# A change to a kernel

A Trainium2 kernel in raw Bass. Each change is traced through the code before it is run; then its result is given, and at the end why.

## The inputs

From the reference program:

~~~python
kernel_name = 'mk_vit_tower_d4_tok_img768_r4_ed808c'
~~~

The reference program's inputs, by name, type and shape:

~~~text
x: float32 [32, 3, 96, 96]
L0_tok_g1: float32 [36, 768]
L0_tok_W: float32 [192, 768]
L0_tok_b: float32 [192]
L0_tok_g2: float32 [36, 192]
L0_attn_w_qkv: float32 [192, 2304]
L0_attn_scale: float32 [12]
L0_attn_w_out: float32 [768, 192]
L0_attn_b_out: float32 [192]
L0_ffn_w_fc_sh: float32 [192, 192]
L0_ffn_w_proj_sh: float32 [192, 192]
L0_ffn_w1: float32 [8, 192, 192]
L0_ffn_w2: float32 [8, 192, 192]
L0_ffn_router_w: float32 [8, 192]
L0_ffn_balance_bias: float32 [8]
L1_attn_w_qkv: float32 [192, 576]
L1_attn_w_proj: float32 [192, 192]
L1_attn_b_proj: float32 [192]
L1_ffn_in_weight: float32 [768, 192]
L1_ffn_in_bias: float32 [768]
L1_ffn_out_weight: float32 [768, 192]
L2_attn_W_attn: float32 [192, 576]
L2_attn_b_attn: float32 [576]
L2_attn_W_proj: float32 [192, 192]
L2_attn_b_proj: float32 [192]
L2_ffn_gumbel_weights: float32 [3]
L2_ffn_n1l_g: float32 [192]
L2_ffn_n1l_b: float32 [192]
L2_ffn_n1s_g: float32 [192]
L2_ffn_n1s_b: float32 [192]
L2_ffn_w_qkv: float32 [192, 576]
L2_ffn_w_proj: float32 [192, 192]
L2_ffn_b_proj: float32 [192]
L2_ffn_n2l_g: float32 [192]
L2_ffn_n2l_b: float32 [192]
L2_ffn_n2s_g: float32 [192]
L2_ffn_n2s_b: float32 [192]
L2_ffn_w_fc1: float32 [192, 768]
L2_ffn_b_fc1: float32 [768]
L2_ffn_w_fc2: float32 [768, 192]
L2_ffn_b_fc2: float32 [192]
L3_attn_in_proj_w: float32 [16, 768, 192]
L3_attn_conv_w: float32 [16, 384, 1, 4]
L3_attn_conv_b: float32 [16, 384]
L3_attn_x_proj_w: float32 [16, 80, 384]
L3_attn_dt_proj_w: float32 [16, 384, 48]
L3_attn_dt_proj_b: float32 [16, 384]
L3_attn_A_log: float32 [16, 384, 16]
L3_attn_D: float32 [16, 384]
L3_attn_out_proj_w: float32 [16, 192, 384]
L3_attn_norm_w: float32 [16, 192]
L3_attn_final_norm_w: float32 [192]
L3_ffn_enc_w: float32 [192, 64]
L3_ffn_enc_b: float32 [64]
L3_ffn_sw_w: float32 [64, 8]
L3_ffn_sw_b: float32 [8]
L3_ffn_w1: float32 [8, 192, 64]
L3_ffn_b1: float32 [8, 64]
L3_ffn_w2: float32 [8, 64, 192]
L3_ffn_b2: float32 [8, 192]
~~~

## The kernel

This version passes the check below. Parts that the changes do not touch are left out, as marked.

~~~python
from contextlib import ExitStack
import numpy as np
import concourse.bass as bass
from concourse import mybir
F32 = mybir.dt.float32
BF16 = mybir.dt.bfloat16
ALU = mybir.AluOpType
ACT = mybir.ActivationFunctionType
AX = mybir.AxisListType
B = 32
N = 36
C = 192
T = B * N
CP = 96
KC = C // CP
IMG = 3
TW = IMG * N
NT = -(-B // IMG)
TP = NT * TW
CH = 384
NCH = T // CH
HALF = T // 2
Q4 = T // 4
# ... lines 24 to 29 left out
DI = 384
JC = DI // 128
ST = 16
DR = 48
# ... lines 34 to 36 left out
        self.sem = nc.alloc_semaphore(name)
        self.base = 0
        self.total = 0
    def at(self, n):
        return n + self.base
# ... lines 42 to 51 left out
def after_first(n):
    return not isinstance(n, int) or n > 0
def bc(ap, shape):
    return ap.broadcast_to(shape)
def build(nc, a, out):
    ctx = ExitStack()
    sig = {}
    def S(name):
        if name not in sig:
            sig[name] = Signal(nc, name)
        return sig[name]
    def sb(stack, name, shape, dt=F32):
        return stack.enter_context(nc.sbuf_tensor(name, shape, dt))
    with ctx:
        h = sb(ctx, "h", [CP, KC, TP])
        xn = sb(ctx, "xn", [CP, KC, TP])
        ones_mean = sb(ctx, "ones_mean", [128, 128])
        ident = sb(ctx, "ident", [128, 128])
        ident_bf = sb(ctx, "ident_bf", [TW, TW], BF16)
        eps = sb(ctx, "eps", [128, 2])
        ones_row = sb(ctx, "ones_row", [1, 128])
        ps = ctx.enter_context(nc.psum_tensor("ps", [128, 8, 512], F32))
        def loaded(group):
            return S("loaded_" + group)
        NB = T // 128
# ... lines 77 to 454 left out
        def project(group, src, weight, bias, dst, res, width=CH):
# ... lines 456 to 504 left out
        def patch_embedding():
            with ExitStack() as st:
# ... lines 507 to 520 left out
                squared, gained, summed, ms_made, root, inv = (S("tok_squared"), S("tok_gained"), S("tok_summed"),
                                                              S("tok_ms"), S("tok_root"), S("tok_inv"))
                embedded, y_done, y_squared, y_gained = S("tok_embedded"), S("tok_y"), S("tok_y_squared"), S("tok_y_gained")
                with nc.Block() as block:
# ... lines 525 to 532 left out
                    def _(act):
# ... lines 534 to 537 left out
                        act.activation(s1[:, :], ps[:CP, 6, :B], ACT.Sqrt, bias=eps[:CP, 1:2],
                                       scale=C / (N * 768.0)).then_inc(root.sem, 1)
# ... lines 540 to 542 left out
                        act.activation(s2[:, :], ps[:CP, 7, :B], ACT.Sqrt, bias=eps[:CP, 1:2],
                                       scale=1.0 / N).then_inc(root.sem, 1)
# ... lines 545 to 632 left out
        def route(name, group, top_n, logits, balance, comb_t):
            tiles = T // 128
            pad = 8 - top_n
            with ExitStack() as st:
# ... lines 637 to 643 left out
                made, scored, stepped, combined, turned = (S("route_logits"), S("route_scored"), S("route_stepped"),
# ... lines 645 to 715 left out
        def l0_ffn():
            with ExitStack() as st:
# ... lines 718 to 725 left out
                hid = sb(st, "moe_hid", [CP, 2, KC, CH])
# ... lines 727 to 739 left out
                hidden, relued, shared_out, weighted, summed, added = (
                    S("moe_hidden"), S("moe_relued"), S("moe_rc_made"), S("moe_weighted"), S("moe_summed"), S("moe_added"))
                with nc.Block() as block:
                    @block.tensor
                    def _(pe):
                        pe.wait_ge(loaded("moe").sem, loaded("moe").total)
                        def first(c, e):
# ... lines 747 to 817 left out
        def gelu_mlp(group, x, chunks, width, variants, bias1, bias2, res, dst, hs):
            hidden, gelued, summed, added, partly = (S("mlp_hidden"), S("mlp_gelued"), S("mlp_summed"), S("mlp_added"),
# ... lines 820 to 824 left out
            with nc.Block() as block:
                @block.tensor
                def _(pe):
                    pe.wait_ge(loaded(group).sem, loaded(group).total)
                    def chunk(c):
                        cols = bass.ds(c * width + col0, width)
# ... lines 831 to 867 left out
                def _(dve):
                    def chunk(c):
                        dve.wait_ge(summed.sem, summed.at(c + 1))
                        cols = bass.ds(c * width + col0, width)
# ... lines 872 to 991 left out
        def l3_ffn():
            R = 64
            with ExitStack() as st:
# ... lines 995 to 1006 left out
                hid = sb(st, "f3_hid", [128, 4, CH])
# ... lines 1008 to 1014 left out
                with nc.Block() as block:
# ... lines 1016 to 1024 left out
                    def _(act):
                        act.wait_ge(encoded.sem, encoded.at(1))
                        act.activation(enc[:, :].rearrange("p (c t) -> p c t", c=NCH), ps[:R, 0:NCH, :CH], ACT.Identity,
                                       bias=be[:, 0:1])
# ... lines 1029 to 1035 left out
                hidden, gelued, weighted, summed, added = (S("f3_hidden"), S("f3_gelued"), S("f3_weighted"),
                                                           S("f3_summed"), S("f3_added"))
                picks = pick[:, :, :].rearrange("p (c e) r -> p c (e r)", e=2)
                with nc.Block() as block:
                    @block.tensor
                    def _(pe):
                        def chunk(c):
                            cols = bass.ds(c * CH, CH)
# ... lines 1044 to 1065 left out
                    def _(act):
                        def chunk(c):
                            for m in range(4):
# ... lines 1069 to 1072 left out
                                act.activation(g[:, m, :], ps[:, m % 2, :CH], ACT.Gelu,
                                               bias=b1[:, m:m + 1]).then_inc(gelued.sem, 1)
# ... lines 1075 to 1078 left out
                    def _(dve):
                        def chunk(c):
                            if after_first(c):
                                dve.wait_ge(summed.sem, summed.at(c))
                            for m in range(4):
                                dve.wait_ge(gelued.sem, gelued.at(4 * c + m + 1))
                                dve.tensor_tensor(hid[:, m, :], g[:, m, :], ps[:, 2 + m % 2, :CH],
# ... lines 1086 to 1088 left out
                            dve.tensor_tensor(hc, hc, ps[:CP, 4:6, :CH], ALU.add).then_inc(added.sem, 1)
                        chunk(0)
                        with dve.Fori(1, NCH) as c:
                            chunk(c)
        def l3_mamba():
            SP = 2 * ST
# ... lines 1095 to 1110 stand in the diff
                w_next = sb(st, "m_w_next", [128, JC, ST + 1 + C])
# ... lines 1112 to 1119 stand in the diff
                w1p = sb(st, "m_w1p", [128, JC, Q4])
                yz = w1p
                u = sb(st, "m_u_t", [128, 2, JC, Q4])
                ndt = sb(st, "m_ndt", [128, 2, JC, Q4])
                dtu = sb(st, "m_dtu", [128, 2, JC, Q4])
                zs = sb(st, "m_zs", [128, 2, JC, Q4])
                proj = sb(st, "m_proj", [PR, 2, Q4])
# ... lines 1127 to 1133 stand in the diff
                u_made, conv0, conv, u_ready = S("m_u_made"), S("m_conv0"), S("m_conv"), S("m_u_ready")
# ... lines 1135 to 1141 stand in the diff
                def cols(q):
                    return slice(q * Q4, (q + 1) * Q4)
                def images(ap):
                    return ap.rearrange("p (b t) -> p b t", t=N)
                def wide(bank):
                    return ps[:, bank:bank + 2, :].rearrange("p b c -> p (b c)")[:, :JQ]
                def pieces(bank):
                    flat = wide(bank)
                    for j, lo, hi, first in ((0, 0, Q4, True), (1, Q4, 512, False), (1, 512, 2 * Q4, True),
                                             (2, 2 * Q4, JQ, False)):
                        yield j, flat[:, lo:hi], slice(lo - j * Q4, hi - j * Q4), first
                def started(Q):
                    return not (isinstance(Q, int) and Q < 0)
                class Norm:
                    @staticmethod
# ... lines 1157 to 1209 stand in the diff
                        if after_first(4 * R):
                            dve.wait_ge(sp_dve.sem, sp_dve.at(4 * R))
                        dve.wait_ge(u_made.sem, u_made.at(R + 1))
                        for j in range(JC):
                            last = dve.tensor_scalar(cv[:, j, :], wide(WB)[:, j * Q4:(j + 1) * Q4], w_mid[:, j, TAP + 3:TAP + 4],
                                                     w_mid[:, j, TAP + 4:TAP + 5], ALU.mult, ALU.add)
                        last.then_inc(conv0.sem, 1)
                    @staticmethod
                    def tap(dve, R, s):
                        if s == 1:
                            dve.wait_ge(conv0.sem, conv0.at(R + 1))
                        else:
                            dve.wait_ge(conv.sem, conv.at(3 * R + s - 1))
                        for j in range(JC):
                            o = images(cv[:, j, :])[:, :, s:]
                            last = dve.scalar_tensor_tensor(o, images(wide(WB)[:, j * Q4:(j + 1) * Q4])[:, :, :N - s],
# ... lines 1226 to 1246 stand in the diff
                        last.then_inc(proj_made.sem, 1)
                    @staticmethod
                    def copy_proj(act, P, q):
                        act.wait_ge(proj_made.sem, proj_made.at(P + 1))
# ... lines 1251 to 1256 stand in the diff
                        pe.wait_ge(proj_copied.sem, proj_copied.at(P + 1))
                        for j, o, t, first in pieces(WB):
                            last = pe.matmul(o, w_dt[:, j * 128:(j + 1) * 128], proj[:DR, q % 2, t], start=first, stop=True,
# ... lines 1260 to 1275 stand in the diff
                        act.activation(w1p[:, :, :], eu[:, :, :], ACT.Identity, bias=1.0).then_inc(sp_act.sem, 1)
                    @staticmethod
                    def softplus_log(act, P):
                        act.wait_ge(sp_dve.sem, sp_dve.at(4 * P + 1))
                        act.activation(w1p[:, :, :], w1p[:, :, :], ACT.Ln).then_inc(sp_act.sem, 1)
                    @staticmethod
                    def rest(dve, P):
                        dve.wait_ge(sp_act.sem, sp_act.at(5 * P + 4))
                        dve.scalar_tensor_tensor(eu[:, :, :], w1p[:, :, :], 1.0, eu[:, :, :], ALU.subtract,
                                                 ALU.subtract).then_inc(sp_dve.sem, 1)
                    @staticmethod
                    def relu_and_log(dve, P):
                        dve.wait_ge(sp_act.sem, sp_act.at(5 * P + 5))
                        dve.scalar_tensor_tensor(cv[:, :, :], cv[:, :, :], 0.0, w1p[:, :, :], ALU.max,
                                                 ALU.add).then_inc(sp_dve.sem, 1)
                    @staticmethod
                    def minus_dt(dve, P, q):
                        dve.wait_ge(sp_dve.sem, sp_dve.at(4 * P + 2))
                        if after_first(P - 1):
                            dve.wait_ge(decayed.sem, decayed.at(ST * (P - 1)))
# ... lines 1296 to 1304 left out
                    def spread_rows(sp, P, q):
# ... lines 1306 to 1311 left out
                        if P >= 2:
                            sp.wait_ge(driven_pool.sem, driven_pool.at(NDP * (P - 1)))
                            sp.wait_ge(driven_dve.sem, driven_dve.at(NDD * (P - 1)))
                        sp.dma_start(bcs[:, q % 2, 0:ST, :], bc(bc_rows[q % 2, 0:ST, :].unsqueeze(0), [128, ST, Q4])
                                     ).then_inc(b_spread.sem, 16)
                        if P >= 2:
                            sp.wait_ge(read_out.sem, read_out.at(ST * (P - 1)))
                        sp.dma_start(bcs[:, q % 2, ST:SP, :], bc(bc_rows[q % 2, ST:SP, :].unsqueeze(0), [128, ST, Q4])
                                     ).then_inc(c_spread.sem, 16)
                def set_a(act, l, Q):
                    act.wait_ge(w_scan.sem, w_scan.at(16 * (l + 1)))
                    if after_first(Q):
                        act.wait_ge(decayed.sem, decayed.at(ST * Q))
                    act.activation(a_pos[:, :, :], w_next[:, :, :ST], ACT.Exp).then_inc(a_set.sem, 1)
                def set_d(act, l, Q):
                    if after_first(Q):
                        act.wait_ge(y_summed.sem, y_summed.at(ST * (Q - 1) + 1))
# ... lines 1329 to 1331 left out
                def set_w(act, l, Q):
                    if after_first(Q):
                        act.wait_ge(out_made.sem, out_made.at(Q))
                    act.activation(w_now[:, :, :], w_next[:, :, ST + 1:], ACT.Copy).then_inc(w_set.sem, 1)
                def decays(act, Q, q, n, l):
                    if n == 0:
                        act.wait_ge(sp_dve.sem, sp_dve.at(4 * Q + 3))
                        act.wait_ge(a_set.sem, a_set.at(l + 1))
                    if after_first(ST * Q + n - 1):
                        act.wait_ge(scanned.sem, scanned.at(ST * Q + n - 1))
                    for j in range(JC):
                        d = images(wide(DECAY + 2 * (n % 2))[:, j * Q4:(j + 1) * Q4])
# ... lines 1344 to 1356 stand in the diff
                    pool.wait_ge(b_spread.sem, b_spread.at(16 * (Q + 1)))
                    if after_first(ST * (Q - 1) + n + 1):
                        pool.wait_ge(y_summed.sem, y_summed.at(ST * (Q - 1) + n + 1))
                    pool.tensor_tensor(hid[:, n, :, :], dtu[:, q % 2, :, :], bc(bcs[:, q % 2, n:n + 1, :], [128, JC, Q4]),
                                       ALU.mult).then_inc(driven_pool.sem, 1)
                def scan(dve, Q, q, n):
                    dve.wait_ge(decayed.sem, decayed.at(ST * Q + n + 1))
                    if n in DRIVE_DVE:
                        dve.wait_ge(driven_dve.sem, driven_dve.at(NDD * Q + DRIVE_DVE.index(n) + 1))
                    else:
                        dve.wait_ge(driven_pool.sem, driven_pool.at(NDP * Q + DRIVE_POOL.index(n) + 1))
                    v = hid[:, n, :, :].rearrange("p j t -> p (j t)")
                    dve.tensor_tensor_scan(v, wide(DECAY + 2 * (n % 2)), v, 0.0, ALU.mult, ALU.add).then_inc(scanned.sem, 1)
                def read(pool, Q, q, n):
                    pool.wait_ge(scanned.sem, scanned.at(ST * Q + n + 1))
                    if n == 0:
                        pool.wait_ge(c_spread.sem, c_spread.at(16 * (Q + 1)))
                    pool.tensor_tensor(hid[:, n, :, :], hid[:, n, :, :], bc(bcs[:, q % 2, ST + n:ST + n + 1, :], [128, JC, Q4]),
                                       ALU.mult).then_inc(read_out.sem, 1)
                def skip_y(pe, Q, q, l):
                    pe.wait_ge(u_ready.sem, u_ready.at(Q + 1))
                    pe.wait_ge(d_set.sem, d_set.at(l + 1))
                    if after_first(Q):
                        pe.wait_ge(gated.sem, gated.at(Q))
                    for j, o, t, first in pieces(YB):
                        pe.matmul(o, diag_d[:, j, :], u[:, q % 2, j, t], start=first, stop=False, skip_group_check=True)
                def sum_y(pe, Q, q, n):
                    pe.wait_ge(read_out.sem, read_out.at(ST * Q + n + 1))
                    v = hid[:, n, :, :].rearrange("p j t -> p (j t)")
                    for lo, hi in ((0, 512), (512, JQ)):
                        last = pe.matmul(wide(YB)[:, lo:hi], ident[:, :], v[:, lo:hi], start=False, stop=n == ST - 1,
                                         skip_group_check=True)
                    last.then_inc(y_summed.sem, 1)
                def gate(dve, Q, q):
                    dve.wait_ge(y_summed.sem, y_summed.at(ST * (Q + 1)))
                    dve.wait_ge(z_ready.sem, z_ready.at(Q + 1))
                    if after_first(Q):
                        dve.wait_ge(out_made.sem, out_made.at(Q))
                    dve.tensor_tensor(yz[:, :, :], zs[:, q % 2, :, :], wide(YB).rearrange("p (j t) -> p j t", j=JC),
                                      ALU.mult).then_inc(gated.sem, 1)
                def out_proj(pe, Q, l, more):
                    pe.wait_ge(gated.sem, gated.at(Q + 1))
# ... lines 1399 to 1404 stand in the diff
                                             start=j == 0, stop=j == JC - 1)
                    last.then_inc(out_made.sem, 1)
                def add_out(dve, Q, q):
                    dve.wait_ge(out_made.sem, out_made.at(Q + 1))
                    dve.tensor_tensor(x[:, :, cols(q)], x[:, :, cols(q)], ps[:CP, WB:WB + 2, :Q4], ALU.add).then_inc(added.sem, 1)
                with nc.Block() as block:
                    @block.sync
# ... lines 1412 to 1419 stand in the diff
                            sp.dma_start(w_mid[:, :, :], a["m_w_mid"][l]).then_inc(w_mid_got.sem, 16)
                            sp.dma_start(w_dt[:, :], a["m_w_dt"][l]).then_inc(w_mid_got.sem, 16)
                        def scan_weights(l):
                            if l:
                                sp.wait_ge(a_set.sem, a_set.at(l))
                                sp.wait_ge(d_set.sem, d_set.at(l))
                                sp.wait_ge(w_set.sem, w_set.at(l))
                            sp.dma_start(w_next[:, :, :], a["m_w_scan"][l]).then_inc(w_scan.sem, 16)
                        def layer(l, last):
                            Q = 4 * l
                            Prepare.spread_rows(sp, Q + 1, 1)
                            if not last:
                                scan_weights(l + 1)
                            Prepare.spread_rows(sp, Q + 2, 2)
                            if not last:
                                in_weights(l + 1)
# ... lines 1436 to 1445 stand in the diff
                            layer(l, l == LAYERS - 1)
                    @block.gpsimd
                    def _(pool):
                        def layer(l, last):
                            for q in range(4):
# ... lines 1451 to 1465 stand in the diff
                        layer(0, False)
                        with pool.Fori(1, LAYERS - 1) as l:
                            layer(l, False)
                        layer(LAYERS - 1, True)
                        for n in range(ST - LAG, ST):
                            read(pool, QUARTERS - 1, 3, n)
                    @block.tensor
                    def _(pe):
                        def layer(l, last):
                            for q in range(4):
                                Q, P, p = 4 * l + q, 4 * l + q + 1, (q + 1) % 4
                                before = started(Q - 1)
                                more = not (last and q == 3)
# ... lines 1479 to 1519 stand in the diff
                        layer(LAYERS - 1, True)
                        for n in range(13, ST):
                            sum_y(pe, QUARTERS - 1, 3, n)
                        out_proj(pe, QUARTERS - 1, LAYERS - 1, False)
                    @block.scalar
                    def _(act):
                        def layer(l, last):
                            for q in range(4):
                                Q, P, p = 4 * l + q, 4 * l + q + 1, (q + 1) % 4
                                more = not (last and q == 3)
                                norm = not (last and q >= 2)
                                if q == 0:
                                    set_a(act, l, Q)
                                decays(act, Q, q, 0, l)
# ... lines 1534 to 1574 stand in the diff
                        layer(LAYERS - 1, True)
                    @block.vector
                    def _(dve):
                        def layer(l, last):
                            for q in range(4):
                                Q, P, p = 4 * l + q, 4 * l + q + 1, (q + 1) % 4
                                before = started(Q - 1)
# ... lines 1582 to 1608 stand in the diff
                            Norm.scale(dve, R, R, 0)
                            Prepare.tap0(dve, R, 0)
                            for s in range(1, 4):
                                Prepare.tap(dve, R, s)
                            if R == 0:
                                Prepare.rest(dve, 0)
# ... lines 1615 to 1620 stand in the diff
                        layer(LAYERS - 1, True)
                        gate(dve, QUARTERS - 1, 3)
                        add_out(dve, QUARTERS - 1, 3)
            with ExitStack() as st:
                fw = sb(st, "final_w", [CP, KC])
                sq = sb(st, "fin_sq", [CP, KC, T])
                std = sb(st, "fin_std", [CP, T])
                fsq, fms, fstd, finv = S("fin_squared"), S("fin_ms"), S("fin_std_made"), S("fin_steps")
                with nc.Block() as block:
                    @block.sync
                    def _(sp):
                        sp.dma_start(fw[:, :], a["final_w"]).then_inc(loaded("final").counted(16), 16)
                    @block.scalar
                    def _(act):
                        act.activation(sq[:, :, :], xn[:, :, :T], ACT.Square).then_inc(fsq.sem, 1)
                        act.wait_ge(fms.sem, fms.at(1))
                        act.activation(std[:, :].rearrange("p (c t) -> p c t", c=NCH), ps[:CP, 0:NCH, :CH], ACT.Sqrt,
                                       bias=eps[:CP, 0:1]).then_inc(fstd.sem, 1)
# ... lines 1639 to 1688 left out
def layouts(i):
# ... lines 1690 to 1752 left out
    proj = i["L3_attn_x_proj_w"].transpose(0, 2, 1)
# ... lines 1754 to 1779 left out
~~~

## The check

Each version is built for the chip and then run in the instruction-level simulator with its race detector on. The run must end, and the outputs must be finite and agree with the reference within bounds. A version can fail by a data race, a semaphore race, a deadlock, NaN or inf, wrong values, a read of memory that it has not written, or a refusal by the build. The simulator fills memory that was never written with NaN and refuses most reads of bytes that still belong to an earlier tile. The race detector takes semaphore waits and drains, with what follows from them, as order. Queue order serves between TensorE's matmuls and transposes, except in the row-tile case below; on another engine it does not order a compute instruction's write after an earlier compute instruction's read, whatever the distance. It also counts as data races, when nothing orders them, two engines on one PSUM bank and 32-partition quadrant, reads included; two matmuls from different row tiles of one tiling mode into one bank and quadrant; and two Pool instructions in which different Q7 cores both read or both write the same 16 partitions, the cores being counted from each operand's start partition. A wait on an engine's compute instruction covers its earlier compute instructions. Most reads of SBUF or PSUM bytes last written under another tensor's name are refused, padding included.

## Change 1, to the kernel above

~~~diff
--- before.py
+++ after.py
@@ -1095,16 +1095,19 @@
             PR = DR + SP
             TAP = PR
             JQ = JC * Q4
-            DRIVE_DVE = (1, 2, 3, 10, 11)
+            DRIVE_DVE = (0, 1, 4, 9, 10, 11, 15)
+            ROW_BANK = {0: 1, 1: 0, 9: 1, 10: 1, 11: 1, 15: 0}
+            ROWS = tuple(ROW_BANK)
             DRIVE_POOL = tuple(n for n in range(ST) if n not in DRIVE_DVE)
             NDD, NDP = len(DRIVE_DVE), len(DRIVE_POOL)
-            LEAD, LAG = 3, 2
+            LEAD, LAG = 4, 1
             DECAY, YB, WB = 0, 4, 6
             QUARTERS = 4 * LAYERS
             x = xn
             layer_norm(h, xn, "ln8")
             with ExitStack() as st:
-                w_in = sb(st, "m_w_in", [CP, KC, 2 * DI])
+                w_in = sb(st, "m_w_in", [CP, KC, DI])
+                w_gate = sb(st, "m_w_gate", [CP, KC, DI])
                 w_norm = sb(st, "m_w_norm", [CP, LAYERS, KC])
                 w_mid = sb(st, "m_w_mid", [128, JC, PR + 6])
                 w_dt = sb(st, "m_w_dt", [DR, DI])
@@ -1112,8 +1115,7 @@
                 w_now = sb(st, "m_w_now", [128, JC, C])
                 diag_d = sb(st, "m_diag_d", [128, JC, 128])
                 a_pos = sb(st, "m_a_pos", [128, JC, ST])
-                rs = sb(st, "m_rs", [CP, Q4])
-                hn = sb(st, "m_hn", [CP, KC, Q4])
+                hn = sb(st, "m_hn", [CP, 2, KC, Q4])
                 sq = hn
                 cv = sb(st, "m_cv", [128, JC, Q4])
                 eu = sb(st, "m_eu", [128, JC, Q4])
@@ -1127,7 +1129,8 @@
                 bcs = sb(st, "m_bcs", [128, 2, 2 * ST, Q4])
                 hid = sb(st, "m_hid", [128, ST, JC, Q4])
                 bc_rows = nc.dram_tensor("bc_rows", [2, SP, Q4], F32, kind="Internal").ap()
-                w_in_got, w_mid_got, w_norm_got = S("m_w_in_got"), S("m_w_mid_got"), S("m_w_norm_got")
+                w_in_got, w_gate_got, w_mid_got, w_norm_got = (S("m_w_in_got"), S("m_w_gate_got"), S("m_w_mid_got"),
+                                                              S("m_w_norm_got"))
                 w_scan, w_set, a_set, d_set = S("m_w_scan"), S("m_w_set"), S("m_a_set"), S("m_d_set")
                 cleared = S("m_cleared")
                 squared, ms, rstd, normed = S("m_squared"), S("m_ms"), S("m_rstd"), S("m_normed")
@@ -1135,7 +1138,7 @@
                 z_made, z_ready = S("m_z_made"), S("m_z_ready")
                 proj_made, proj_copied, dt_made, sp_act, sp_dve = (S("m_proj_made"), S("m_proj_copied"), S("m_dt_made"),
                                                                    S("m_softplus_act"), S("m_softplus_dve"))
-                bc_out, b_spread, c_spread = S("m_bc_out"), S("m_b_spread"), S("m_c_spread")
+                bc_out, b_spread, c_spread, b_row = S("m_bc_out"), S("m_b_spread"), S("m_c_spread"), S("m_b_row")
                 decayed, driven_dve, driven_pool, scanned, read_out, y_summed = (
                     S("m_decayed"), S("m_driven_dve"), S("m_driven_pool"), S("m_scanned"), S("m_read_out"), S("m_y_summed"))
                 gated, out_made, added = S("m_gated"), S("m_out_made"), S("m_added")
@@ -1157,53 +1160,55 @@
                     def square(act, R, q):
                         if after_first(R - 3):
                             act.wait_ge(added.sem, added.at(R - 3))
-                        if after_first(R):
-                            act.wait_ge(z_made.sem, z_made.at(R))
-                        act.activation(sq[:, :, :], x[:, :, cols(q)], ACT.Square).then_inc(squared.sem, 1)
-                    @staticmethod
-                    def mean(pe, R):
+                        if after_first(R - 1):
+                            act.wait_ge(z_made.sem, z_made.at(R - 1))
+                        act.activation(sq[:, q % 2, :, :], x[:, :, cols(q)], ACT.Square).then_inc(squared.sem, 1)
+                    @staticmethod
+                    def mean(pe, R, q):
                         pe.wait_ge(squared.sem, squared.at(R + 1))
                         if after_first(R):
                             pe.wait_ge(sp_act.sem, sp_act.at(5 * (R - 1) + 1))
                         if after_first(R - 2):
                             pe.wait_ge(added.sem, added.at(R - 2))
                         for k in range(KC):
-                            last = pe.matmul(ps[:CP, WB, :Q4], ones_mean[:CP, :CP], sq[:, k, :], start=k == 0, stop=k == KC - 1)
+                            last = pe.matmul(ps[:CP, WB, :Q4], ones_mean[:CP, :CP], sq[:, q % 2, k, :], start=k == 0, stop=k == KC - 1)
                         last.then_inc(ms.sem, 1)
                     @staticmethod
-                    def log(act, R):
+                    def log(act, R, q):
                         act.wait_ge(ms.sem, ms.at(R + 1))
-                        act.activation(rs[:, :], ps[:CP, WB, :Q4], ACT.Ln, bias=eps[:CP, 0:1]).then_inc(rstd.sem, 1)
-                    @staticmethod
-                    def exp(act, R):
+                        act.activation(hn[:, q % 2, 0, :], ps[:CP, WB, :Q4], ACT.Ln, bias=eps[:CP, 0:1]).then_inc(rstd.sem, 1)
+                    @staticmethod
+                    def exp(act, R, q):
                         act.wait_ge(rstd.sem, rstd.at(2 * R + 1))
-                        act.activation(ps[:CP, WB, :Q4], rs[:, :], ACT.Exp, scale=-0.5).then_inc(rstd.sem, 1)
+                        act.activation(ps[:CP, WB, :Q4], hn[:, q % 2, 0, :], ACT.Exp, scale=-0.5).then_inc(rstd.sem, 1)
                     @staticmethod
                     def scale(dve, R, q, l):
                         dve.wait_ge(rstd.sem, rstd.at(2 * R + 2))
                         for k in range(KC):
                             w = w_norm[:, l, k:k + 1] if isinstance(l, int) else w_norm[:, bass.ds(l, 1), k]
-                            last = dve.scalar_tensor_tensor(hn[:, k, :], x[:, k, cols(q)], w, ps[:CP, WB, :Q4],
+                            last = dve.scalar_tensor_tensor(hn[:, q % 2, k, :], x[:, k, cols(q)], w, ps[:CP, WB, :Q4],
                                                             ALU.mult, ALU.mult)
                         last.then_inc(normed.sem, 1)
                 class Prepare:
                     @staticmethod
-                    def in_proj(pe, first_column, made):
+                    def in_proj(pe, w, q, made):
                         for j, o, t, first in pieces(WB):
                             for k in range(KC):
-                                c = first_column + j * 128
-                                last = pe.matmul(o, w_in[:, k, c:c + 128], hn[:, k, t], start=first and k == 0,
+                                last = pe.matmul(o, w[:, k, j * 128:(j + 1) * 128], hn[:, q % 2, k, t], start=first and k == 0,
                                                  stop=k == KC - 1, skip_group_check=True)
                         last.then_inc(made.sem, 1)
                     @staticmethod
-                    def u_proj(pe, R, l):
+                    def u_proj(pe, R, q, l):
                         pe.wait_ge(w_in_got.sem, w_in_got.at(16 * (l + 1)))
                         pe.wait_ge(normed.sem, normed.at(R + 1))
-                        Prepare.in_proj(pe, 0, u_made)
-                    @staticmethod
-                    def z_proj(pe, P):
-                        pe.wait_ge(conv.sem, conv.at(3 * (P + 1)))
-                        Prepare.in_proj(pe, DI, z_made)
+                        if after_first(R - 1):
+                            pe.wait_ge(driven_dve.sem, driven_dve.at(NDD * (R - 2) + DRIVE_DVE.index(11) + 1))
+                        Prepare.in_proj(pe, w_in, q, u_made)
+                    @staticmethod
+                    def z_proj(pe, Q, q, l):
+                        pe.wait_ge(w_gate_got.sem, w_gate_got.at(16 * (l + 1)))
+                        pe.wait_ge(driven_dve.sem, driven_dve.at(NDD * Q + 2))
+                        Prepare.in_proj(pe, w_gate, q, z_made)
                     @staticmethod
                     def tap0(dve, R, l):
                         dve.wait_ge(w_mid_got.sem, w_mid_got.at(32 * (l + 1)))
@@ -1226,21 +1231,24 @@
                                                             w_mid[:, j, TAP + 3 - s:TAP + 4 - s], o, ALU.mult, ALU.add)
                         last.then_inc(conv.sem, 1)
                     @staticmethod
-                    def silus(act, P, q):
+                    def silu_u(act, P, q):
                         act.wait_ge(conv.sem, conv.at(3 * P + 3))
                         if after_first(P - 1):
                             act.wait_ge(sp_dve.sem, sp_dve.at(4 * (P - 1)))
                             act.wait_ge(y_summed.sem, y_summed.at(ST * (P - 2) + 1))
                         act.activation(u[:, q % 2, :, :], cv[:, :, :], ACT.Silu).then_inc(u_ready.sem, 1)
-                        act.wait_ge(z_made.sem, z_made.at(P + 1))
-                        if after_first(P - 1):
-                            act.wait_ge(gated.sem, gated.at(P - 1))
+                    @staticmethod
+                    def silu_z(act, Q, q):
+                        act.wait_ge(z_made.sem, z_made.at(Q + 1))
+                        if after_first(Q - 1):
+                            act.wait_ge(gated.sem, gated.at(Q - 1))
                         act.activation(zs[:, q % 2, :, :], wide(WB).rearrange("p (j t) -> p j t", j=JC),
                                        ACT.Silu).then_inc(z_ready.sem, 1)
                     @staticmethod
                     def mid_proj(pe, P, q):
                         pe.wait_ge(u_ready.sem, u_ready.at(P + 1))
-                        pe.wait_ge(z_ready.sem, z_ready.at(P + 1))
+                        if after_first(P):
+                            pe.wait_ge(z_ready.sem, z_ready.at(P))
                         for j in range(JC):
                             last = pe.matmul(ps[:PR, WB, :Q4], w_mid[:, j, 0:PR], u[:, q % 2, j, :],
                                              start=j == 0, stop=j == JC - 1)
@@ -1251,6 +1259,7 @@
                         if after_first(P - 1):
                             act.wait_ge(dt_made.sem, dt_made.at(P - 1))
                             act.wait_ge(bc_out.sem, bc_out.at(16 * (P - 1)))
+                            act.wait_ge(driven_dve.sem, driven_dve.at(NDD * (P - 1)))
                         act.activation(proj[:, q % 2, :], ps[:PR, WB, :Q4], ACT.Copy).then_inc(proj_copied.sem, 1)
                     @staticmethod
                     def dt_proj(pe, P, q):
@@ -1260,16 +1269,22 @@
                                              skip_group_check=True)
                         last.then_inc(dt_made.sem, 1)
                     @staticmethod
-                    def softplus_act(act, P):
+                    def softplus_in(act, P):
                         act.wait_ge(dt_made.sem, dt_made.at(P + 1))
                         for j in range(JC):
                             last = act.activation(cv[:, j, :], wide(WB)[:, j * Q4:(j + 1) * Q4], ACT.Identity,
                                                   bias=w_mid[:, j, TAP + 5:TAP + 6])
                         last.then_inc(sp_act.sem, 1)
+                    @staticmethod
+                    def softplus_abs(act, P):
                         act.wait_ge(sp_act.sem, sp_act.at(5 * P + 1))
                         act.activation(eu[:, :, :], cv[:, :, :], ACT.Abs).then_inc(sp_act.sem, 1)
+                    @staticmethod
+                    def softplus_exp(act, P):
                         act.wait_ge(sp_act.sem, sp_act.at(5 * P + 2))
                         act.activation(eu[:, :, :], eu[:, :, :], ACT.Exp, scale=-1.0).then_inc(sp_act.sem, 1)
+                    @staticmethod
+                    def softplus_one(act, P):
                         act.wait_ge(sp_act.sem, sp_act.at(5 * P + 3))
                         if after_first(P - 1):
                             act.wait_ge(out_made.sem, out_made.at(P - 1))
@@ -1344,13 +1359,38 @@
                         last = act.activation(d[:, :, 1:], images(ndt[:, q % 2, j, :])[:, :, 1:], ACT.Exp,
                                               scale=a_pos[:, j, n:n + 1])
                     last.then_inc(decayed.sem, 1)
+                def spread_row(pe, Q, q, n):
+                    pe.wait_ge(proj_copied.sem, proj_copied.at(Q + 1))
+                    if n == 9:
+                        if after_first(Q):
+                            pe.wait_ge(added.sem, added.at(Q))
+                        else:
+                            pe.wait_ge(sp_act.sem, sp_act.at(5 * (Q + 1) + 1))
+                    if n in (10, 11):
+                        pe.wait_ge(driven_dve.sem, driven_dve.at(NDD * Q + DRIVE_DVE.index(n)))
+                    if n == 15:
+                        pe.wait_ge(conv.sem, conv.at(3 * (min(Q + 3, QUARTERS) if isinstance(Q, int) else Q + 3)))
+                    if n == 0:
+                        if after_first(Q):
+                            pe.wait_ge(driven_dve.sem, driven_dve.at(NDD * (Q - 1) + DRIVE_DVE.index(11) + 1))
+                        else:
+                            pe.wait_ge(conv.sem, conv.at(6))
+                    if n == 1 and after_first(Q):
+                        pe.wait_ge(driven_dve.sem, driven_dve.at(NDD * Q))
+                    row = DR + n
+                    pe.matmul(ps[:, WB + ROW_BANK[n], :Q4], bc(ident[:PR, row:row + 1], [PR, 128]), proj[:, q % 2, :],
+                              start=True, stop=True).then_inc(b_row.sem, 1)
                 def drive_dve(dve, Q, q, n):
-                    i = DRIVE_DVE.index(n)
                     dve.wait_ge(sp_dve.sem, sp_dve.at(4 * Q + 4))
                     if after_first(ST * (Q - 1) + n + 1):
                         dve.wait_ge(y_summed.sem, y_summed.at(ST * (Q - 1) + n + 1))
-                    dve.wait_ge(b_spread.sem, b_spread.at(16 * (Q + 1)))
-                    dve.tensor_tensor(hid[:, n, :, :], dtu[:, q % 2, :, :], bc(bcs[:, q % 2, n:n + 1, :], [128, JC, Q4]),
+                    if n in ROWS:
+                        dve.wait_ge(b_row.sem, b_row.at(len(ROWS) * Q + ROWS.index(n) + 1))
+                        row = ps[:, WB + ROW_BANK[n]:WB + ROW_BANK[n] + 1, :Q4]
+                    else:
+                        dve.wait_ge(b_spread.sem, b_spread.at(16 * (Q + 1)))
+                        row = bcs[:, q % 2, n:n + 1, :]
+                    dve.tensor_tensor(hid[:, n, :, :], dtu[:, q % 2, :, :], bc(row, [128, JC, Q4]),
                                       ALU.mult).then_inc(driven_dve.sem, 1)
                 def drive_pool(pool, Q, q, n):
                     pool.wait_ge(sp_dve.sem, sp_dve.at(4 * Q + 4))
@@ -1399,6 +1439,8 @@
                     pe.wait_ge(w_set.sem, w_set.at(l + 1))
                     if more:
                         pe.wait_ge(sp_act.sem, sp_act.at(5 * (Q + 2) + 1))
+                    else:
+                        pe.wait_ge(z_ready.sem, z_ready.at(min(Q + 2, QUARTERS)))
                     for m in range(KC):
                         for j in range(JC):
                             last = pe.matmul(ps[:CP, WB + m, :Q4], w_now[:, j, m * CP:(m + 1) * CP], yz[:, j, :],
@@ -1412,8 +1454,12 @@
                     def _(sp):
                         def in_weights(l):
                             if l:
+                                sp.wait_ge(u_made.sem, u_made.at(4 * l))
+                            sp.dma_start(w_in[:, :, :], a["m_w_in"][l][:, :, :DI]).then_inc(w_in_got.sem, 16)
+                        def gate_weights(l):
+                            if l:
                                 sp.wait_ge(z_made.sem, z_made.at(4 * l))
-                            sp.dma_start(w_in[:, :, :], a["m_w_in"][l]).then_inc(w_in_got.sem, 16)
+                            sp.dma_start(w_gate[:, :, :], a["m_w_in"][l][:, :, DI:]).then_inc(w_gate_got.sem, 16)
                         def mid_weights(l):
                             if l:
                                 sp.wait_ge(sp_act.sem, sp_act.at(20 * l - 4))
@@ -1436,10 +1482,12 @@
                             Prepare.spread_rows(sp, Q + 3, 3)
                             if not last:
                                 mid_weights(l + 1)
+                                gate_weights(l + 1)
                                 Prepare.spread_rows(sp, Q + 4, 0)
                         sp.dma_start(w_norm[:, :, :], a["m_w_norm"]).then_inc(w_norm_got.sem, 16)
                         in_weights(0)
                         mid_weights(0)
+                        gate_weights(0)
                         scan_weights(0)
                         Prepare.spread_rows(sp, 0, 0)
                         for l in range(LAYERS):
@@ -1451,15 +1499,15 @@
                                 Q, P, p = 4 * l + q, 4 * l + q + 1, (q + 1) % 4
                                 more = not (last and q == 3)
                                 for n in range(ST):
-                                    if n >= LAG:
-                                        read(pool, Q, q, n - LAG)
-                                    elif started(Q - 1):
-                                        read(pool, Q - 1, (q - 1) % 4, ST + n - LAG)
                                     m = n + LEAD
                                     if m < ST and m in DRIVE_POOL:
                                         drive_pool(pool, Q, q, m)
                                     if m >= ST and more and m - ST in DRIVE_POOL:
                                         drive_pool(pool, P, p, m - ST)
+                                    if n >= LAG:
+                                        read(pool, Q, q, n - LAG)
+                                    elif started(Q - 1):
+                                        read(pool, Q - 1, (q - 1) % 4, ST + n - LAG)
                         for n in range(LEAD):
                             if n in DRIVE_POOL:
                                 drive_pool(pool, 0, 0, n)
@@ -1479,41 +1527,48 @@
                                 norm = not (last and q >= 2)
                                 if before:
                                     sum_y(pe, Q - 1, (q - 1) % 4, 13)
+                                    sum_y(pe, Q - 1, (q - 1) % 4, 14)
+                                Prepare.z_proj(pe, Q, q, l)
                                 if before:
-                                    sum_y(pe, Q - 1, (q - 1) % 4, 14)
                                     sum_y(pe, Q - 1, (q - 1) % 4, 15)
                                 if more:
-                                    Prepare.z_proj(pe, P)
+                                    Prepare.mid_proj(pe, P, p)
+                                    Prepare.dt_proj(pe, P, p)
                                 skip_y(pe, Q, q, l)
                                 sum_y(pe, Q, q, 0)
-                                if more:
-                                    Prepare.mid_proj(pe, P, p)
-                                sum_y(pe, Q, q, 1)
-                                if more:
-                                    Prepare.dt_proj(pe, P, p)
-                                sum_y(pe, Q, q, 2)
                                 if before:
                                     out_proj(pe, Q - 1, l if q else l - 1, more)
+                                sum_y(pe, Q, q, 1)
+                                sum_y(pe, Q, q, 2)
+                                if norm:
+                                    Norm.mean(pe, Q + 2, (q + 2) % 4)
+                                spread_row(pe, Q, q, 9)
                                 sum_y(pe, Q, q, 3)
+                                spread_row(pe, Q, q, 10)
                                 sum_y(pe, Q, q, 4)
-                                if norm:
-                                    Norm.mean(pe, Q + 2)
+                                spread_row(pe, Q, q, 11)
                                 sum_y(pe, Q, q, 5)
                                 sum_y(pe, Q, q, 6)
-                                sum_y(pe, Q, q, 7)
-                                sum_y(pe, Q, q, 8)
                                 if norm:
-                                    Prepare.u_proj(pe, Q + 2, l + 1 if q >= 2 else l)
-                                for n in range(9, 13):
+                                    Prepare.u_proj(pe, Q + 2, (q + 2) % 4, l + 1 if q >= 2 else l)
+                                for n in range(7, 11):
                                     sum_y(pe, Q, q, n)
+                                spread_row(pe, Q, q, 15)
+                                if more:
+                                    spread_row(pe, P, p, 0)
+                                sum_y(pe, Q, q, 11)
+                                if more:
+                                    spread_row(pe, P, p, 1)
+                                sum_y(pe, Q, q, 12)
                         pe.wait_ge(cleared.sem, cleared.at(1))
-                        Norm.mean(pe, 0)
-                        Prepare.u_proj(pe, 0, 0)
-                        Prepare.z_proj(pe, 0)
+                        Norm.mean(pe, 0, 0)
+                        Prepare.u_proj(pe, 0, 0, 0)
                         Prepare.mid_proj(pe, 0, 0)
                         Prepare.dt_proj(pe, 0, 0)
-                        Norm.mean(pe, 1)
-                        Prepare.u_proj(pe, 1, 0)
+                        Norm.mean(pe, 1, 1)
+                        Prepare.u_proj(pe, 1, 1, 0)
+                        spread_row(pe, 0, 0, 0)
+                        spread_row(pe, 0, 0, 1)
                         layer(0, False)
                         with pe.Fori(1, LAYERS - 1) as l:
                             layer(l, False)
@@ -1534,41 +1589,48 @@
                                 decays(act, Q, q, 1, l)
                                 if q == 0:
                                     set_d(act, l, Q)
-                                for n in range(2, 6):
-                                    decays(act, Q, q, n, l)
+                                decays(act, Q, q, 2, l)
                                 if more:
-                                    Prepare.silus(act, P, p)
+                                    Prepare.silu_u(act, P, p)
+                                Prepare.silu_z(act, Q, q)
+                                decays(act, Q, q, 3, l)
+                                if more:
+                                    Prepare.copy_proj(act, P, p)
+                                decays(act, Q, q, 4, l)
+                                if norm:
+                                    Norm.square(act, Q + 2, (q + 2) % 4)
+                                decays(act, Q, q, 5, l)
+                                if more:
+                                    Prepare.softplus_in(act, P)
+                                    Prepare.softplus_abs(act, P)
                                 decays(act, Q, q, 6, l)
                                 if more:
-                                    Prepare.copy_proj(act, P, p)
+                                    Prepare.softplus_exp(act, P)
+                                    Prepare.softplus_one(act, P)
                                 decays(act, Q, q, 7, l)
-                                if more:
-                                    Prepare.softplus_act(act, P)
-                                decays(act, Q, q, 8, l)
                                 if q == 0:
                                     set_w(act, l, Q)
-                                if norm:
-                                    Norm.square(act, Q + 2, (q + 2) % 4)
-                                decays(act, Q, q, 9, l)
+                                decays(act, Q, q, 8, l)
                                 if more:
                                     Prepare.softplus_log(act, P)
                                 if norm:
-                                    Norm.log(act, Q + 2)
-                                decays(act, Q, q, 10, l)
-                                if norm:
-                                    Norm.exp(act, Q + 2)
-                                for n in range(11, ST):
+                                    Norm.log(act, Q + 2, (q + 2) % 4)
+                                    Norm.exp(act, Q + 2, (q + 2) % 4)
+                                for n in range(9, ST):
                                     decays(act, Q, q, n, l)
                         Norm.square(act, 0, 0)
-                        Norm.log(act, 0)
-                        Norm.exp(act, 0)
-                        Prepare.silus(act, 0, 0)
+                        Norm.log(act, 0, 0)
+                        Norm.exp(act, 0, 0)
+                        Prepare.silu_u(act, 0, 0)
                         Prepare.copy_proj(act, 0, 0)
-                        Prepare.softplus_act(act, 0)
+                        Prepare.softplus_in(act, 0)
+                        Prepare.softplus_abs(act, 0)
+                        Prepare.softplus_exp(act, 0)
+                        Prepare.softplus_one(act, 0)
                         Norm.square(act, 1, 1)
                         Prepare.softplus_log(act, 0)
-                        Norm.log(act, 1)
-                        Norm.exp(act, 1)
+                        Norm.log(act, 1, 1)
+                        Norm.exp(act, 1, 1)
                         layer(0, False)
                         with act.Fori(1, LAYERS - 1) as l:
                             layer(l, False)
@@ -1582,27 +1644,37 @@
                                 more = not (last and q == 3)
                                 norm = not (last and q >= 2)
                                 for n in range(ST):
-                                    if n + 1 in DRIVE_DVE:
-                                        drive_dve(dve, Q, q, n + 1)
+                                    if n == 3:
+                                        drive_dve(dve, Q, q, 4)
                                     scan(dve, Q, q, n)
-                                    if n == 3 and before:
+                                    if n == 2 and before:
                                         gate(dve, Q - 1, (q - 1) % 4)
-                                    if n == 8 and before:
+                                    if n == 5 and before:
                                         add_out(dve, Q - 1, (q - 1) % 4)
+                                    if n == 6:
+                                        if more:
+                                            Prepare.rest(dve, P)
+                                        drive_dve(dve, Q, q, 9)
+                                    if n == 7:
+                                        drive_dve(dve, Q, q, 10)
+                                    if n == 8:
+                                        if more:
+                                            Prepare.relu_and_log(dve, P)
+                                        drive_dve(dve, Q, q, 11)
+                                        if norm:
+                                            Norm.scale(dve, Q + 2, (q + 2) % 4, l + 1 if q >= 2 else l)
                                     if n == 9 and more:
-                                        Prepare.rest(dve, P)
-                                    if n == 10 and more:
-                                        Prepare.relu_and_log(dve, P)
-                                    if n == 11 and more:
                                         Prepare.minus_dt(dve, P, p)
-                                    if n == 11 and norm:
-                                        Norm.scale(dve, Q + 2, (q + 2) % 4, l + 1 if q >= 2 else l)
-                                    if n == 11 and more:
                                         Prepare.dt_u(dve, P, p)
-                                    if n == 12 and norm:
+                                    if n == 10 and norm:
                                         Prepare.tap0(dve, Q + 2, l + 1 if q >= 2 else l)
-                                    if n > 12 and norm:
-                                        Prepare.tap(dve, Q + 2, n - 12)
+                                    if 11 <= n <= 13 and norm:
+                                        Prepare.tap(dve, Q + 2, n - 10)
+                                    if n == 14:
+                                        drive_dve(dve, Q, q, 15)
+                                    if n == 15 and more:
+                                        drive_dve(dve, P, p, 0)
+                                        drive_dve(dve, P, p, 1)
                         dve.memset(ps[:, DECAY:DECAY + 4, :], 0.0).then_inc(cleared.sem, 1)
                         dve.wait_ge(w_norm_got.sem, w_norm_got.at(16))
                         for R in range(2):
@@ -1615,6 +1687,8 @@
                                 Prepare.relu_and_log(dve, 0)
                                 Prepare.minus_dt(dve, 0, 0)
                                 Prepare.dt_u(dve, 0, 0)
+                        drive_dve(dve, 0, 0, 0)
+                        drive_dve(dve, 0, 0, 1)
                         layer(0, False)
                         with dve.Fori(1, LAYERS - 1) as l:
                             layer(l, False)
~~~

### Trace

**Step 1. Hunks in order.**
- Constants: `DRIVE_DVE` has seven entries, `ROW_BANK` maps rows 0, 9, 10, 11 to bank 7 and rows 1, 15 to... corrected from the text: `{0: 1, 1: 0, 9: 1, 10: 1, 11: 1, 15: 0}` puts 0, 9, 10, 11 in bank 7 and 1, 15 in bank 6. LEAD is 4, LAG is 1.
- SBUF: `w_in` is halved, `w_gate` added, `rs` dropped, `hn` doubled by `q % 2`.
- Signals: `m_w_gate_got` and `m_b_row` are new.
- Norm: slots in `hn`; `square` waits `z_made.at(R - 1)`; log and exp use `hn[.., 0, :]`.
- Projections: `u_proj` and `z_proj` wait on `driven_dve`; z moves into its own quarter Q; `silus` is split.
- `copy_proj` gains a `driven_dve` wait; softplus is split in four.
- `spread_row` (PE, banks 6 and 7) and a PSUM operand in `drive_dve` are new.
- `out_proj` gains an else wait; SP gains `gate_weights`; Pool, PE, ACT and DVE are reordered.

**Step 2. Space.** Per partition: printed outer buffers 9504·2+512+512+216+8+512 = 20768. Weights: 3072+3072+1032+1536+2508+2304+1536+192 = 15252, plus 8 bytes per layer. `hn` 4608, `cv`, `eu`, `w1p` 10368, the four doubled tiles 27648, `proj` 2304, `bcs` 73728, `hid` 55296. The sum is 209972 plus `w_norm`. The Trainium skill (SBUF) gives about 208 KiB, 212992 bytes. On the printed buffers under 3000 bytes remain; growth is 2304 − 1152 = 1152. It fits on the printed buffers.

**Step 3. Is the row matmul legal and right?** `bc(ident[:PR, row:row + 1], [PR, 128])` is K = 80, M = 128 with a zero column step; the moving side is `proj[:, q % 2, :]`, 288 columns. Output is proj[row] on all partitions, 288 fp32, inside one bank. `row = DR + n` is at most 63 of 80, and `copy_proj` wrote all 80 rows. The DVE reads one PSUM input, `[128, 1, 288]` broadcast to three, beside SBUF `dtu`, which VectorE may do. Row tiles all begin at partition 0.

**Step 4. Row counts.** PE issues for each quarter 0, 1 (at the previous quarter's end), then 9, 10, 11, 15: `ROWS` order, six per quarter. DVE drives 0, 1, 4, 9, 10, 11, 15, seven per quarter, the index order. Pool drives 2, 3 early, then 5, 6, 7, 8, 12, 13, 14: `m = n + 4` yields these, 2 and 3 of P at n = 14, 15. The prelude supplies the first pairs. The tail reads only n = 15. Counts agree.

**Step 5. Banks 6 and 7 through a middle quarter Q.** Each write against its last reader:
- `z_proj(Q)`: waits `NDD * Q + 2`, so rows 0 and 1 have been read.
- `mid_proj(P)`: waits `z_ready.at(P)`, which is `silu_z(Q)`.
- `dt_proj(P)`: waits `proj_copied.at(P + 1)`.
- `out_proj(Q - 1)`: waits `5 * (Q - 1 + 2) + 1` = 5P + 1, `softplus_in(P)`.
- `mean(Q + 2)`, bank 6: waits `added.at(Q)`, so `add_out(Q - 1)` is over. Row 9, bank 7, waits the same.
- Rows 10, 11: `DRIVE_DVE.index` 4 and 5, so rows 9 and 10 have been consumed.
- `u_proj(Q + 2)`: normed covers bank 6; `NDD * Q + 6` covers row 11.
- Row 15, bank 6: conv 3(Q + 3), all taps of Q + 2.
- Row 0 of P, bank 7: row 11 driven, taps already waited for.
- Row 1 of P, bank 6: `driven_dve.at(NDD * P)`, row 15 driven.
While ACT and DVE use bank 6 for the norm, rows 9 to 11 use bank 7. No pairing is unordered.

**Step 6. First and last quarters.** At Q = 0 there is no `out_proj`; `mean(2)` and row 9 wait `sp_act` 6. Prelude row 0 waits conv 6, both quarters' taps. At Q = QUARTERS − 2 there is no norm: row 9 waits for added, row 15's `min(Q + 3, QUARTERS)` asks only for taps that exist. In the last quarter `out_proj(Q - 1)` takes the else branch, z_ready QUARTERS, so `silu_z` is over; the final `out_proj` waits gated, and that gate follows the drive of row 15 on DVE. Closed.

**Step 7. Does anything overwrite `hn` early?** `square(R)` writes slot R % 2, last read by `z_proj(R - 2)`; `z_made.at(R - 1)` is that. `log` overwrites sq's first half after `ms`; `exp` waits 2R + 1; `scale` waits 2R + 2. R = 0 and 1 use fresh slots.

**Step 8. `proj`, `zs`, `w1p`, `dtu`.** `copy_proj(P)` reuses the slot of P − 2, whose row 15 is covered by `driven_dve.at(NDD * (P - 1))`. `silu_z` waits `gated.at(Q - 1)`, the reader of Q − 2. `gate` overwrites `yz`, which is `w1p`, after DVE's own `relu_and_log` read: queue order is not enough. Earlier scans wait for decays, which waited `sp_dve` 4Q + 3, so the read is covered. `softplus_one(P)` waits `out_made.at(P - 1)`, the `yz` reader. `dt_u` lies partly in omitted lines; Q − 1's scans already waited for all its drives, so the `dtu` reuse is ordered.

**Step 9. Can the queues wait in a circle?** Follow Q. d2, then `silu_z` needs `z_proj(Q)`, behind `sum_y(Q - 1, 14)`, read at Pool n = 15 of the quarter before; that read stands behind `drive_pool(Q, 3)`, needing dt_u from n = 9 and b_spread. Gate after scan 2 needs `sum_y(Q - 1, 15)`, read at Pool n = 0. `copy_proj` follows d3, which needs scan 1. `softplus_in` follows d5, needing scan 3; then `out_proj`, then add_out after scan 5. `softplus_one` follows d6 and `rest` scan 6. Row 9 needs sums 0 to 2 and added. Log and exp follow d8; relu and scale follow scan 8; u_proj needs sums to 6, tap0 follows scan 10. Taps end at scan 13, row 15, drive 15 after scan 14, then rows 0 and 1. Every wait points backward.

**Step 10. SP.** `in_weights(l + 1)` waits u_made 4l + 4, met in quarter 4l + 1, and is needed in 4l + 2. `mid_weights` comes before `gate_weights`, so tap0 in 4l + 2 is not blocked. `gate_weights` waits `z_proj(4l + 3)`, early in 4l + 3; `spread_rows(4l + 4)` follows, needed only at that quarter's end. Each weight semaphore has one transfer in flight per wait. The head of `spread_rows` is left out, so its opening waits cannot be checked.

**Step 11. Pool and hid.** Drives of P into hid[2], hid[3] wait y_summed of Q for those rows; DVE drives of hid[0], hid[1] do likewise. All Pool operands start at partition 0, so cores keep their partitions.

**Step 12. Weighing.** No fault was found. The riskiest new access is row 15 and then row 1 into bank 6 beside the convolution taps; `conv.at(3 * ...)` and `driven_dve.at(NDD * Q)` close it. Remaining doubt lies in the narrow space and the omitted lines. The forecast is a pass.

Verdict before the run: it passes the check (chance of passing: 83 in 100).

### Result

The version passed the check. It also gave the right result on a Trainium2 chip.

## Why change 1 passed

A near version failed with a data race:

~~~text
PsumBankConflict: PSUM bank conflict (core 0): PE WRITE(ps) and the earlier Activation READ(ps) both use PSUM bank 6, partitions 0-31, and nothing orders them: the earlier instruction is Activation instruction #4754 and engine PE is only synchronized with Activation instructions through #4753.
Prior Instruction I-9299 : ACT Activation wait:S[m_gated]>=62 out=[dt.float32@m_zs_set+864:[[1728, 128], [1, 864]]] in=[dt.float32@ps_set+3072:[[4096, 128], [1, 864]], 0, 1, 0] func=ActivationFunctionType.Silu  update:S[m_z_ready]++1
[cut]
~~~

From that version to this one:

~~~diff
--- before.py
+++ after.py
@@ -1440,4 +1440,6 @@
                     if more:
                         pe.wait_ge(sp_act.sem, sp_act.at(5 * (Q + 2) + 1))
+                    else:
+                        pe.wait_ge(z_ready.sem, z_ready.at(min(Q + 2, QUARTERS)))
                     for m in range(KC):
                         for j in range(JC):
~~~

The easiest place to break is the last quarter. The change moves z into its own quarter: `z_proj(pe, Q, q, l)` fills banks 6 and 7, and `silu_z` reads them through `wide(WB)`. In other quarters `mid_proj` waits `z_ready.at(P)` and `out_proj` waits `sp_act`, which ACT raises after `silu_z`. With `more` false both are gone, and `out_proj(pe, Q - 1, ...)` starts after `sum_y(pe, Q, q, 0)`. Its `gated.at(Q + 1)` covers only the previous quarter's z.

The added `pe.wait_ge(z_ready.sem, z_ready.at(min(Q + 2, QUARTERS)))` orders it.

The near version lacks that line. Its message shows the Silu read of bank 6, waiting `S[m_gated]>=62`, writing `m_zs_set+864`. If the signal's base is 0, `gated.at(Q - 1)` gives quarter 63, whose slot 1 starts at 3 × 288 = 864. The PE instruction is not named; it is likely `out_proj`'s first matmul into `WB`. The rule, from the checker and the PSUM page, is that two engines on one bank and quadrant need an order between them.

The trace in hindsight. The forecast was right. Step 6 decided it: it takes the else branch in the last quarter and finds "z_ready QUARTERS", since min(Q − 1 + 2, QUARTERS) is QUARTERS.

Step 10 is false in "Each weight semaphore has one transfer in flight per wait": `w_mid_got` takes two, `w_mid` and `w_dt`, 16 each. The wait asks the full 32(l + 1), so nothing breaks.

The space sum recounts to 209972 plus `w_norm` on the printed buffers. Steps 8 and 10 leaned partly on left-out lines (`dt_u`, the head of `spread_rows`); the pass settles those doubts, and space, for the simulator, and the chip gave the right result. Step 12 ranked row 15 and row 1 riskiest; the near run shows `out_proj` in the last quarter.

To carry over. When a change moves a PSUM producer and its reader to another loop trip, list the conditional waits that ordered the next writer of that bank, and check the last trip, where those branches drop out.
